# A change to a kernel

A Trainium2 kernel in Tile for eight cores. Each change is traced through the code before it is run; then its result is given, and at the end why.

## The inputs

From the reference program:

~~~python
kernel_name = 'mk_sandwich_d1_jaxref_r4_6f7050'
~~~

The reference program's inputs, by name, type and shape, before any split over the cores:

~~~text
L0_attn_x: bfloat16 [2, 2048, 256]
L0_attn_w_qkv: bfloat16 [256, 768]
L0_attn_w_proj: bfloat16 [256, 256]
L0_attn_q_gamma: bfloat16 [16]
L0_attn_q_beta: bfloat16 [16]
L0_attn_k_gamma: bfloat16 [16]
L0_attn_k_beta: bfloat16 [16]
L0_ffn_router_w: bfloat16 [8, 256]
L0_ffn_experts_bias: bfloat16 [8]
L0_ffn_w1: bfloat16 [8, 256, 512]
L0_ffn_w3: bfloat16 [8, 256, 512]
L0_ffn_w2: bfloat16 [8, 512, 256]
L0_ffn_sw1: bfloat16 [1, 256, 512]
L0_ffn_sw3: bfloat16 [1, 256, 512]
L0_ffn_sw2: bfloat16 [1, 512, 256]
~~~

## The kernel

This version passes the check below.

~~~python
import concourse.bass as bass
import concourse.tile as tile
from concourse import mybir
from concourse.masks import make_identity
from collections import defaultdict
from contextlib import ExitStack
F32 = mybir.dt.float32
BF = mybir.dt.bfloat16
HF = mybir.dt.float16
U32 = mybir.dt.uint32
I32 = mybir.dt.int32
ALU = mybir.AluOpType
ACTF = mybir.ActivationFunctionType
AX = mybir.AxisListType
ET = mybir.EngineType
EPS = 1e-5
P = 128
NB = 4
NT = 16
H = 16
D = 16
C = 256
E = 9
HID = 512
RSQRT_MAGIC = float(0x5F3759DF)
SAFE = 80.0
def input_shard_spec():
    return {"L0_attn_x": ("core_a", None, None)}
def kernel(tc, ins, outs):
    nc = tc.nc
    out = outs[0]
    x = ins["L0_attn_x"]
    V, S, G, PE, SY = nc.vector, nc.scalar, nc.gpsimd, nc.tensor, nc.sync
    with ExitStack() as ctx:
        const = ctx.enter_context(tc.sbuf_pool(name="const", bufs=1))
        work = ctx.enter_context(tc.sbuf_pool(name="work", bufs=2))
        small = ctx.enter_context(tc.sbuf_pool(name="small", bufs=4))
        ptp = ctx.enter_context(tc.sbuf_pool(name="ptp", bufs=4))
        pss = ctx.enter_context(tc.psum_pool(name="pss", bufs=2))
        psa = ctx.enter_context(tc.psum_pool(name="psa", bufs=1))
        psx = ctx.enter_context(tc.psum_pool(name="psx", bufs=3))
        pid = SY.partition_id()
        gq = const.tile([P, D], BF, name="gq")
        bq = const.tile([P, D], BF, name="bq")
        gk = const.tile([P, D], BF, name="gk")
        wqkv = const.tile([P, 2, 768], BF, name="wqkv")
        S.dma_start(out=gq[:], in_=ins["L0_attn_q_gamma"][:].partition_broadcast(P))
        S.dma_start(out=bq[:], in_=ins["L0_attn_q_beta"][:].partition_broadcast(P))
        S.dma_start(out=gk[:], in_=ins["L0_attn_k_gamma"][:].partition_broadcast(P))
        S.dma_start(out=wqkv[:], in_=ins["L0_attn_w_qkv"][:, :].rearrange("(c p) n -> p c n", p=P))
        xt = []
        for j in range(4):
            t = const.tile([P, 4, C], BF, name=f"x{j}")
            off = ((pid + j) % 4) * 512
            SY.dma_start(out=t[:], in_=x[0, bass.ds(off, 512), :].rearrange("(p n) d -> p n d", n=4))
            xt.append(t)
        ident = const.tile([P, P], BF, name="ident")
        make_identity(nc, ident[:])
        identh = const.tile([P, P], HF, name="identh")
        KT = const.tile([P, 4, 2048], HF, name="KT")
        QT = const.tile([P, 4, 4, 512], HF, name="QT")
        VA = const.tile([P, NT, H, D + 1], HF, name="VA")
        shift = const.tile([P, NB, H], HF, name="shift")
        kaug = [const.tile([P, H, 32], HF, name=f"kaug{i}") for i in range(4)]
        qaug = const.tile([P, H, 32], HF, name="qaug")
        nhalf = const.tile([P, 1], F32, name="nhalf")
        G.memset(nhalf[:], -0.5)
        for t in kaug + [qaug]:
            G.memset(t[:].bitcast(U32), 0)
        for t in kaug:
            G.memset(t[:, :, D], 1.0)
        G.memset(QT[:, 2].bitcast(U32), 0)
        G.memset(QT[:, 3].bitcast(U32), 0)
        iota8 = const.tile([P, 8], F32, name="iota8")
        G.iota(iota8[:], [[1, 8]], base=0, channel_multiplier=0, allow_small_or_imprecise_dtypes=True)
        ebias = const.tile([P, 8], BF, name="ebias")
        rw = const.tile([8, C], BF, name="rw")
        rwT = const.tile([P, 2, 8], HF, name="rwT")
        wp = const.tile([P, 2, C], BF, name="wp")
        w1 = const.tile([P, E, 2, HID], BF, name="w1")
        w3 = const.tile([P, E, 2, HID], BF, name="w3")
        w2 = const.tile([P, E, 4, C], BF, name="w2")
        SY.dma_start(out=wp[:], in_=ins["L0_attn_w_proj"][:, :].rearrange("(c p) n -> p c n", p=P))
        SY.dma_start(out=ebias[:], in_=ins["L0_ffn_experts_bias"][:].partition_broadcast(P))
        SY.dma_start(out=rw[:], in_=ins["L0_ffn_router_w"][:, :])
        for e in [8] + list(range(8)):
            if e == 8:
                a, b, c = ins["L0_ffn_sw1"][0, :, :], ins["L0_ffn_sw3"][0, :, :], ins["L0_ffn_sw2"][0, :, :]
            else:
                a, b, c = ins["L0_ffn_w1"][e, :, :], ins["L0_ffn_w3"][e, :, :], ins["L0_ffn_w2"][e, :, :]
            SY.dma_start(out=w1[:, e], in_=a.rearrange("(c p) h -> p c h", p=P))
            SY.dma_start(out=w3[:, e], in_=b.rearrange("(c p) h -> p c h", p=P))
            SY.dma_start(out=w2[:, e], in_=c.rearrange("(k p) d -> p k d", p=P))
        wcs = {k: const.tile([P, 2, 768], HF, name=k + "wc") for k in ("", "f")}
        pf = [""]
        def centre(lo):
            wc = wcs[pf[0]]
            src = wqkv[:, :, lo:lo + 256].rearrange("p c (h d) -> p c h d", d=D)
            mw = small.tile([P, 2, H], F32, name="mw")
            V.tensor_reduce(mw[:], src, AX.X, ALU.add)
            yield
            for c in range(2):
                V.scalar_tensor_tensor(wc[:, c, lo:lo + 256].rearrange("p (h d) -> p h d", d=D),
                                       mw[:, c].unsqueeze(2).broadcast_to([P, H, D]), -1.0 / D, src[:, c],
                                       ALU.mult, ALU.add)
        qab = const.tile([P, 2, D], F32, name="qab")
        qa, qb = qab[:, 0, :], qab[:, 1, :]
        flag = const.tile([P, 1], I32, name="flag")
        def q_affine():
            V.scalar_tensor_tensor(qa, gq[:], 0.25, gk[:], ALU.mult, ALU.mult)
            V.scalar_tensor_tensor(qb, bq[:], 0.25, gk[:], ALU.mult, ALU.mult)
            am = small.tile([P, 2], F32, name="am")
            V.tensor_reduce(am[:], qab[:], AX.X, ALU.max, apply_absolute_value=True)
            V.tensor_scalar(flag[:], am[:, 0:1], am[:, 1:2], SAFE / 32.0, ALU.add, ALU.is_gt)
            mb = small.tile([P, 1], F32, name="mb")
            V.tensor_scalar(mb[:], am[:, 0:1], am[:, 1:2], -16.0, ALU.add, ALU.mult)
            V.tensor_copy(shift[:].rearrange("p n h -> p (n h)"), mb[:].broadcast_to([P, NB * H]))
        def rsqrt(dst, v, shape):
            y = small.tile(shape, F32, name="ry")
            V.tensor_scalar(y[:].bitcast(I32), v.bitcast(I32), -0.5, RSQRT_MAGIC, ALU.mult, ALU.add)
            for it in range(2):
                a = small.tile(shape, F32, name="ra")
                V.scalar_tensor_tensor(a[:], y[:], -0.5, y[:], ALU.mult, ALU.mult)
                V.tensor_tensor(a[:], a[:], v, ALU.mult)
                last, y = y, None if it else small.tile(shape, F32, name="ry")
                V.scalar_tensor_tensor(dst if it else y[:], a[:], 1.5, last[:], ALU.add, ALU.mult)
        xh = {}
        def norm(tbs):
            k = len(tbs)
            mv = small.tile([P, k, 2], F32, name=f"xmv{k}")
            for i, tb in enumerate(tbs):
                st = small.tile([P, 6], F32, name="st")
                V.bn_stats(st[:], xt[tb // 4][:, tb % 4, :])
                V.bn_aggr(mv[:, i, :], st[:])
            ve = small.tile([P, k], F32, name=f"xve{k}")
            V.tensor_scalar(ve[:], mv[:, :, 1], EPS, None, ALU.add)
            rs = small.tile([P, k], F32, name=f"xrs{k}")
            G.tensor_tensor(rs[:], ve[:], nhalf[:].broadcast_to([P, k]), ALU.pow)
            yield
            for i, tb in enumerate(tbs):
                if i % 2 == 0:
                    xh[tb // 2] = work.tile([P, 2, C], HF, name=pf[0] + "xh", bufs=4)
                V.tensor_scalar(xh[tb // 2][:, i % 2, :], xt[tb // 4][:, tb % 4, :], mv[:, i, 0:1], rs[:, i:i + 1],
                                ALU.subtract, ALU.mult)
        xTs, kin, kss, kau = {}, {}, {}, {}
        def stA(pr):
            px = psx.tile([P, 2, 2, P], HF, name="x")
            for i in range(2):
                for c in range(2):
                    PE.transpose(px[:, c, i, :], xh[pr][:, i, c * P:(c + 1) * P], identh[:])
            if pr < 2:
                xT = const.tile([P, 2, 2, P], HF, name=f"{pf[0]}xTo{pr}")
            else:
                xT = work.tile([P, 2, 2, P], HF, name=pf[0] + "xT")
            yield
            V.tensor_copy(xT[:], px[:])
            xTs[pr] = xT
        def kv(pr, i):
            t = psx.tile([P, 512], F32, name="x")
            for c in range(2):
                PE.matmul(t[:], lhsT=xTs[pr][:, c, i, :], rhs=wcs[pf[0]][:, c, 256:768], start=c == 0, stop=c == 1)
            return t
        def evac_kv(pr, i, t):
            if i == 0:
                kin[pr] = work.tile([P, 2, C], HF, name=pf[0] + "kin")
            S.copy(kin[pr][:, i, :], t[:, :C])
            S.copy(VA[:, 2 * pr + i, :, :D], t[:, C:].rearrange("p (h d) -> p h d", d=D))
        def stB(pr, i):
            t = kv(pr, i)
            yield
            evac_kv(pr, i, t)
            if i == 0:
                kss[pr] = small.tile([P, 2, H], F32, name="kss")
            sq = work.tile([P, C], HF, name=pf[0] + "sq")
            G.tensor_tensor(sq[:], kin[pr][:, i, :], kin[pr][:, i, :], ALU.mult)
            V.tensor_reduce(kss[pr][:, i, :], sq[:].rearrange("p (h d) -> p h d", d=D), AX.X, ALU.add)
            if i == 1:
                knorm(pr)
        def kscale(eng, pr, i, rs):
            kau[pr] = kaug[2 * (pr % 2):2 * (pr % 2) + 2]
            eng.tensor_tensor(kau[pr][i][:, :, :D], kin[pr][:, i, :].rearrange("p (h d) -> p h d", d=D),
                              rs.unsqueeze(2).broadcast_to([P, H, D]), ALU.mult)
        def knorm(pr):
            v = small.tile([P, 2, H], F32, name="kv")
            V.tensor_scalar(v[:], kss[pr][:], 1.0 / D, EPS, ALU.mult, ALU.add)
            rs = small.tile([P, 2, H], F32, name="krs")
            rsqrt(rs[:], v[:], [P, 2, H])
            for i in range(2):
                kscale(G, pr, i, rs[:, i, :])
        def stC(pr, blocks=(0, 1)):
            pt = psx.tile([P, 4, len(blocks), P], HF, name="x")
            for k, i in enumerate(blocks):
                for g in range(4):
                    PE.transpose(pt[:, g, k, :], kau[pr][i][:, 4 * g:4 * g + 4, :].rearrange("p h d -> p (h d)"), identh[:])
            lo = (2 * pr + blocks[0]) * P
            return V.tensor_copy(KT[:, :, lo:lo + len(blocks) * P].rearrange("p g (i t) -> p g i t", t=P), pt[:])
        def qmm(n):
            pq = psx.tile([P, 512], F32, name="x")
            for c in range(2):
                PE.matmul(pq[:, :C], lhsT=xTs[n // 2][:, c, n % 2, :], rhs=wcs[pf[0]][:, c, :256], start=c == 0, stop=c == 1)
            return pq
        def qscale(n, pq, rq):
            q1 = work.tile([P, H, D], F32, name=pf[0] + "q1")
            V.tensor_tensor(q1[:], pq[:, :C].rearrange("p (h d) -> p h d", d=D),
                            qa.unsqueeze(1).broadcast_to([P, H, D]), ALU.mult)
            yield
            V.tensor_tensor(q1[:], q1[:], rq.unsqueeze(2).broadcast_to([P, H, D]), ALU.mult)
            V.tensor_tensor(qaug[:, :, :D], q1[:], qb.unsqueeze(1).broadcast_to([P, H, D]), ALU.add)
            V.tensor_copy(qaug[:, :, D], shift[:, n, :])
        def stQ(n):
            pq = qmm(n)
            yield
            sq = work.tile([P, C], F32, name=pf[0] + "sqq")
            S.activation(sq[:], pq[:, :C], ACTF.Square)
            rq = small.tile([P, H], F32, name="rq")
            sc = qscale(n, pq, rq[:])
            next(sc)
            ss = small.tile([P, H], F32, name="ssq")
            V.tensor_reduce(ss[:], sq[:].rearrange("p (h d) -> p h d", d=D), AX.X, ALU.add)
            vq = small.tile([P, H], F32, name="vq")
            V.tensor_scalar(vq[:], ss[:], 1.0 / D, EPS, ALU.mult, ALU.add)
            rsqrt(rq[:], vq[:], [P, H])
            finish(sc)
        def stQT(n, early=False):
            pt = psx.tile([P, 4, P], HF, name="x")
            for g in range(4):
                PE.transpose(pt[:, g, :], qaug[:, 4 * g:4 * g + 4, :].rearrange("p h d -> p (h d)"), identh[:])
            for r in range(4):
                rows = slice(32 * r, 32 * r + 32)
                if early and r % 2:
                    S.copy(QT[rows, r, :, n * P:(n + 1) * P], pt[rows])
                else:
                    V.tensor_copy(QT[rows, r, :, n * P:(n + 1) * P], pt[rows])
        def finish(gen):
            for _ in gen or ():
                pass
        avs, pts = {}, {}
        def qk(i, tiled):
            n, tb, p = i // 32, (i // 2) % 16, i % 2
            s = pss.tile([P, 1024], F32, name="s")
            if not tiled:
                for b in range(2):
                    PE.matmul(s[:, b * 512:(b + 1) * 512], lhsT=KT[:, 2 * p + b, tb * P:(tb + 1) * P],
                              rhs=QT[:, :, 2 * p + b, n * P:(n + 1) * P], start=True, stop=True)
                return s
            for k in range(4):
                for b in range(2):
                    r, g = (k + b) % 4, 2 * p + b
                    PE.matmul(s[:, b * 512 + r * P:b * 512 + (r + 1) * P],
                              lhsT=KT[32 * r:32 * r + 32, g, tb * P:(tb + 1) * P],
                              rhs=QT[32 * r:32 * r + 32, r, g, n * P:(n + 1) * P], start=True, stop=True)
            return s
        def av(i):
            pt = pts.pop(i)
            n, tb, p = i // 32, (i // 2) % 16, i % 2
            if i % 32 == 0:
                avs[n] = psa.tile([P, H, D + 1], F32, name="av")
            a = avs[n]
            for k in range(8):
                h = 8 * p + k
                PE.matmul(a[:, h, :], lhsT=pt[:, k * P:(k + 1) * P], rhs=VA[:, tb, h, :],
                          start=(i % 32 == 0 and k == 0), stop=(tb == NT - 1), skip_group_check=True)
        def ln_stats(src):
            st = small.tile([P, 6], F32, name="lst")
            V.bn_stats(st[:], src)
            mv = small.tile([P, 2], F32, name="lmv")
            V.bn_aggr(mv[:], st[:])
            ve = small.tile([P, 1], F32, name="ve")
            V.tensor_scalar(ve[:], mv[:, 1:2], EPS, None, ALU.add)
            rs = small.tile([P, 1], F32, name="lrs")
            G.tensor_tensor(rs[:], ve[:], nhalf[:], ALU.pow)
            return mv, rs
        blk = defaultdict(dict)
        def h_out(n):
            B, a = blk[n], avs[n]
            rec = small.tile([P, H], F32, name="rec")
            V.reciprocal(rec[:], a[:, :, D])
            B["o"] = work.tile([P, H, D], HF, name="o")
            V.tensor_tensor(B["o"][:], a[:, :, :D], rec[:].unsqueeze(2).broadcast_to([P, H, D]), ALU.mult)
        def h_oT(n):
            B = blk[n]
            po = psx.tile([P, 2, P], HF, name="x")
            for c in range(2):
                PE.transpose(po[:, c, :], B["o"][:, 8 * c:8 * c + 8, :].rearrange("p h d -> p (h d)"), identh[:])
            B["oT"] = work.tile([P, 2, P], HF, name="oT")
            V.tensor_copy(B["oT"][:], po[:])
        def h_proj(n):
            B = blk[n]
            pp = psx.tile([P, 512], F32, name="x")
            for c in range(2):
                PE.matmul(pp[:, :C], lhsT=B["oT"][:, c, :], rhs=wp[:, c, :], start=c == 0, stop=c == 1)
            mv, rs = ln_stats(pp[:, :C])
            t = work.tile([P, C], F32, name="t")
            V.tensor_scalar(t[:], pp[:, :C], mv[:, 0:1], rs[:], ALU.subtract, ALU.mult)
            x1 = work.tile([P, C], F32, name="x1", bufs=3)
            V.tensor_tensor(x1[:], t[:], xt[0][:, n, :], ALU.add)
            mv, rs = ln_stats(x1[:])
            xn = work.tile([P, C], HF, name="xn")
            V.tensor_scalar(xn[:], x1[:], mv[:, 0:1], rs[:], ALU.subtract, ALU.mult)
            B["x1"], B["xn"] = x1, xn
        def h_xT(n):
            B = blk[n]
            px = psx.tile([P, 2, P], HF, name="x")
            for c in range(2):
                PE.transpose(px[:, c, :], B["xn"][:, c * P:(c + 1) * P], identh[:])
            B["xT"] = work.tile([P, 2, P], HF, name="x2T")
            V.tensor_copy(B["xT"][:], px[:])
        def h_router(n):
            B = blk[n]
            pl = psx.tile([P, 512], F32, name="x")
            for i in range(2):
                PE.matmul(pl[:, :8], lhsT=B["xT"][:, i, :], rhs=rwT[:, i, :], start=i == 0, stop=i == 1)
            lg = small.tile([P, 8], F32, name="lg")
            V.tensor_tensor(lg[:], pl[:, :8], ebias[:], ALU.add)
            mx = small.tile([P, 8], F32, name="mx")
            V.max(mx[:], lg[:])
            ix = small.tile([P, 8], U32, name="ix")
            V.max_index(ix[:], mx[:], lg[:])
            dl = small.tile([P, 1], F32, name="dl")
            V.tensor_tensor(dl[:], mx[:, 0:1], mx[:, 1:2], ALU.subtract)
            ixf = small.tile([P, 2], F32, name="ixf")
            V.tensor_copy(ixf[:], ix[:, 0:2])
            B["dl"], B["ixf"] = dl, ixf
        def h_weights(n):
            B = blk[n]
            th0 = small.tile([P, 1], F32, name="th0")
            S.activation(th0[:], B["dl"][:], ACTF.Tanh, scale=0.5)
            wa = small.tile([P, 1], F32, name="wa")
            V.tensor_scalar(wa[:], th0[:], 1.0, 0.25, ALU.add, ALU.mult)
            wb = small.tile([P, 1], F32, name="wb")
            V.tensor_scalar(wb[:], wa[:], -1.0, 0.5, ALU.mult, ALU.add)
            cw1 = small.tile([P, 8], F32, name="cw1")
            V.tensor_scalar(cw1[:], iota8[:], B["ixf"][:, 0:1], wa[:], ALU.is_equal, ALU.mult)
            cw2 = small.tile([P, 8], F32, name="cw2")
            V.tensor_scalar(cw2[:], iota8[:], B["ixf"][:, 1:2], wb[:], ALU.is_equal, ALU.mult)
            B["cw"] = small.tile([P, 8], F32, name="cw")
            V.tensor_tensor(B["cw"][:], cw1[:], cw2[:], ALU.add)
        order = [8] + list(range(8))
        def m_half(n, ei, half, silu):
            B, e = blk[n], order[ei]
            gu = psx.tile([P, 2, 2, P], F32, name="x")
            for wi, w in enumerate((w1, w3)):
                for k in range(2):
                    hb = 2 * half + k
                    for c in range(2):
                        PE.matmul(gu[:, wi, k, :], lhsT=w[:, e, c, hb * P:(hb + 1) * P], rhs=B["xT"][:, c, :],
                                  start=c == 0, stop=c == 1)
            yield
            if half == 0:
                B["h", ei] = work.tile([P, 4, P], BF, name="h", bufs=3)
            h = B["h", ei][:, 2 * half:2 * half + 2, :]
            th = work.tile([P, 2, P], F32, name="th", bufs=3)
            if silu:
                S.activation(th[:], gu[:, 0], ACTF.Silu)
                V.scalar_tensor_tensor(h, th[:], 2.0, gu[:, 1], ALU.mult, ALU.mult)
            else:
                S.activation(th[:], gu[:, 0], ACTF.Tanh, scale=0.5)
                sg = work.tile([P, 2, P], F32, name="sg", bufs=3)
                V.scalar_tensor_tensor(sg[:], th[:], 1.0, gu[:, 0], ALU.add, ALU.mult)
                V.tensor_tensor(h, sg[:], gu[:, 1], ALU.mult)
        def m_down(n, ei):
            B, e = blk[n], order[ei]
            h = B.pop(("h", ei))
            py = psx.tile([P, 512], F32, name="x")
            for k in range(4):
                PE.matmul(py[:, :C], lhsT=h[:, k, :], rhs=w2[:, e, k, :], start=k == 0, stop=k == 3)
            if ei == 0:
                B["acc"] = work.tile([P, C], F32, name="acc")
                V.tensor_scalar(B["acc"][:], py[:, :C], 0.5, None, ALU.mult)
            else:
                V.scalar_tensor_tensor(B["acc"][:], py[:, :C], B["cw"][:, e:e + 1], B["acc"][:], ALU.mult, ALU.add)
        def m_final(n):
            B = blk[n]
            mv, rs = ln_stats(B["acc"][:])
            t = work.tile([P, C], F32, name="t")
            V.tensor_scalar(t[:], B["acc"][:], mv[:, 0:1], rs[:], ALU.subtract, ALU.mult)
            mine = work.tile([P, C], BF, name="mine")
            V.tensor_tensor(mine[:], t[:], B["x1"][:], ALU.add)
            every = work.tile([P, 8, C], BF, name="every", bufs=4)
            with tc.collective(replica_groups=[list(range(8))], shared_outs=[every[:]], sems=1) as cc:
                (recv,) = cc.sems
                cc.remote_dma_broadcast_einops(every[:], mine[:], remote_sem=recv, repeat="R p f -> S p R f")
                cc.wait_inc(recv, 16, acquire=[every[:]])
            SY.dma_start(out=out[:, :, :].flatten().rearrange("(r p n d) -> n p r d", r=8, p=P, n=4)[n], in_=every[:])
        def router_w():
            prw = psx.tile([P, 2, 8], BF, name="x")
            for c in range(2):
                PE.transpose(prw[:, c, :], rw[:, c * P:(c + 1) * P], ident[:8, :8])
            V.tensor_copy(rwT[:], prw[:])
        def true_max():
            pf[0] = "f"
            G.memset(shift[:], 0.0)
            G.memset(VA[:, :, :, D], 1.0)
            finish(centre(256))
            finish(centre(0))
            S.copy(wcs["f"][:, :, 512:], wqkv[:, :, 512:])
            for j in range(4):
                finish(norm([4 * j + i for i in range(4)]))
                for pr in (2 * j, 2 * j + 1):
                    finish(stA(pr))
                    finish(stB(pr, 0))
                    finish(stB(pr, 1))
                    stC(pr)
            for n in range(NB):
                finish(stQ(n))
                stQT(n)
            mxs = const.tile([P, NB, H, 2], F32, name="mxs")
            for n in range(NB):
                for h in range(H):
                    g, r = h // 4, h % 4
                    for c in range(2):
                        s = pss.tile([P, 1024], F32, name="s")
                        for k in range(2):
                            lo = c * 1024 + k * 512
                            PE.matmul(s[:, k * 512:(k + 1) * 512], lhsT=QT[32 * r:32 * r + 32, r, g, n * P:(n + 1) * P],
                                      rhs=KT[32 * r:32 * r + 32, g, lo:lo + 512], start=True, stop=True)
                        V.tensor_reduce(mxs[:, n, h, c:c + 1], s[:], AX.X, ALU.max)
            mx1 = const.tile([P, NB, H], F32, name="mx1")
            V.tensor_reduce(mx1[:], mxs[:], AX.X, ALU.max)
            V.tensor_scalar(shift[:], mx1[:], -1.0, None, ALU.mult)
            pf[0] = ""
            for d in (xh, xTs, kin, kss, kau):
                d.clear()
        total = NB * 32
        with tc.manual_schedule(engines={ET.PE, ET.Activation, ET.DVE}):
            V.tensor_copy(identh[:], ident[:])
            for r in range(2):
                V.memset(QT[:, r].bitcast(U32), 0)
            warm = const.tile([P, 1], F32, name="warm")
            S.activation(warm[:], nhalf[:], ACTF.Sqrt, scale=-1.0)
            q_affine()
            far = nc.values_load(flag[0:1, 0:1], engines=(ET.PE, ET.Activation, ET.DVE, ET.Pool), min_val=0, max_val=1)
            with tc.If(far > 0):
                true_max()
            S.copy(wcs[""][:, :, 512:], wqkv[:, :, 512:])
            n0, n1, ck, cq = norm([0, 1]), norm([2, 3]), centre(256), centre(0)
            next(n0)
            finish(ck)
            finish(n0)
            a0, a1, a2 = stA(0), stA(1), stA(2)
            next(a0)
            next(cq)
            finish(a0)
            finish(cq)
            k0, k1, pq = kv(0, 0), kv(0, 1), qmm(0)
            next(n1)
            sq0 = work.tile([P, 3, C], F32, name="sq0", bufs=1)
            ss0 = small.tile([P, 3, H], F32, name="ss0")
            v0 = small.tile([P, 3, H], F32, name="v0")
            rs0 = small.tile([P, 3, H], F32, name="rs0")
            for i, t in enumerate((k0, k1, pq)):
                S.activation(sq0[:, i, :], t[:, :C], ACTF.Square)
            evac_kv(0, 0, k0)
            evac_kv(0, 1, k1)
            G.memset(VA[:, :, :, D], 1.0)
            for i in range(2):
                V.tensor_reduce(ss0[:, i, :], sq0[:, i, :].rearrange("p (h d) -> p h d", d=D), AX.X, ALU.add)
            sc = qscale(0, pq, rs0[:, 2, :])
            next(sc)
            V.tensor_reduce(ss0[:, 2, :], sq0[:, 2, :].rearrange("p (h d) -> p h d", d=D), AX.X, ALU.add)
            V.tensor_scalar(v0[:], ss0[:], 1.0 / D, EPS, ALU.mult, ALU.add)
            S.activation(v0[:], v0[:], ACTF.Sqrt)
            S.activation(warm[:], nhalf[:], ACTF.Exp)
            V.reciprocal(rs0[:], v0[:])
            kscale(G, 0, 1, rs0[:, 1, :])
            kscale(V, 0, 0, rs0[:, 0, :])
            finish(sc)
            stC(0, (0,))
            stQT(0, True)
            last = stC(0, (1,))
            finish(n1)
            next(a1)
            finish(a1)
            b10, b11 = stB(1, 0), stB(1, 1)
            next(b10)
            next(b11)
        with tc.manual_schedule(engines={ET.PE, ET.Activation}):
            side = defaultdict(list)
            def at(step, f, *a):
                side[step].append(lambda: f(*a))
            posts = [b10, b11]
            with tc.issue_after(last.ins):
                finish(norm([4, 5, 6, 7]))
            gate = [last]
            def later_norm(tbs):
                with tc.issue_after(gate[0].ins):
                    finish(norm(tbs))
            def keep_c(m):
                gate[0] = stC(m)
            at(0, stA, 2)
            at(2, stB, 2, 0)
            at(2, keep_c, 1)
            at(3, stB, 2, 1)
            at(1, stA, 3)
            at(6, keep_c, 2)
            for m in range(3, 8):
                if m % 2 == 0:
                    at(max(0, 4 * m - 18), later_norm, [2 * m + i for i in range(4)])
                if m > 3:
                    at(4 * m - 11, stA, m)
                at(4 * m - 9 + (m == 3), stB, m, 0)
                at(4 * m - 8 + (m == 3), stB, m, 1)
                at(4 * m - 2, keep_c, m)
            at(24, router_w)
            for n, st in ((1, 21), (2, 48), (3, 80)):
                at(st, stQ, n)
                at(st + 6, stQT, n)
            end = 0
            for n in range(NB):
                b = 32 * (n + 1)
                at(b, h_out, n)
                at(b + 1, h_oT, n)
                at(b + 2, h_proj, n)
                at(b + 8, h_xT, n)
                at(b + 9, h_router, n)
                at(b + 11, h_weights, n)
                for k in range(18):
                    st = b + 10 + (k * 32 // 18 if n < NB - 1 else k)
                    at(st, m_half, n, k // 2, k % 2, st >= total)
                    if k % 2 == 1:
                        at(st + 3, m_down, n, k // 2)
                at(st + 4, m_final, n)
                end = max(end, st + 5)
            tiled = lambda i: False
            s_next = qk(0, tiled(0))
            ready = []
            for i in range(end):
                if i < total:
                    s_cur = s_next
                    if i + 1 < total:
                        s_next = qk(i + 1, tiled(i + 1))
                    pts[i] = ptp.tile([P, 1024], BF, name="pt")
                    S.activation(pts[i][:], s_cur[:], ACTF.Exp)
                for g in posts:
                    finish(g)
                posts = []
                while ready and (ready[0] % 32 or i >= ready[0] + 2):
                    av(ready.pop(0))
                if i < total:
                    ready.append(i)
                    if i == total - 1:
                        while ready:
                            av(ready.pop(0))
                for f in side[i]:
                    g = f()
                    if g is not None:
                        next(g)
                        posts.append(g)
~~~

## The check

Each version is built for the chip and then run in the instruction-level simulator with its race detector on. The run must end, and the outputs must be finite and agree with the reference within bounds. A version can fail by a data race, a semaphore race, a deadlock, NaN or inf, wrong values, a read of memory that it has not written, or a refusal by the build. The simulator fills memory that was never written with NaN and refuses most reads of bytes that still belong to an earlier tile. Tile gives a tile its slot at its first write; tiles of one tag take their slots in the order in which the code first writes them, while other ready work may be reordered; a deadlock over slots is found when the kernel is built.

## Change 1, to the kernel above

~~~diff
--- before.py
+++ after.py
@@ -521,7 +521,7 @@
                         at(st + 3, m_down, n, k // 2)
                 at(st + 4, m_final, n)
                 end = max(end, st + 5)
-            tiled = lambda i: False
+            tiled = lambda i: i >= 36
             s_next = qk(0, tiled(0))
             ready = []
             for i in range(end):
~~~

### Trace

1. The diff has one hunk. `tiled = lambda i: False` becomes `tiled = lambda i: i >= 36`. Calls to `qk(i, ...)` with i from 36 to 127 now take the second body. That body touches the PSUM tag "s" (`pss`, bufs=2, 4 KiB or two banks per tile), reads `KT` and `QT` in 32-row slices, and issues eight matmuls instead of two. No new tile, tag, semaphore or shape of a tile appears.

2. Which call switches first? `qk(0, tiled(0))` passes False. In the loop, `s_next = qk(i + 1, tiled(i + 1))` at i=35 makes the call with 36: n = 36//32 = 1, tb = 18 % 16 = 2, p = 0. The last call is 127: n=3, tb=15, p=1. Calls 0 to 35 are unchanged.

3. Do the new matmuls cover the whole tile that Exp reads? For b=0, r = k % 4 runs 0,1,2,3. For b=1, r = (k+1) % 4 runs 1,2,3,0. The columns `b * 512 + r * P` are therefore 0,128,256,384 and 640,768,896,512, each 128 wide. All 1024 columns are written once over 128 partitions, so `S.activation(pts[i][:], s_cur[:], ACTF.Exp)` finds no hole.

4. Are the values the same? The untiled form contracts 128 rows of `KT[:, g, ...]` with `QT[:, :, g, ...]`, whose r-th block is zero except in rows 32r to 32r+31: `stQT` writes only `QT[rows, r, :, ...]` and the memsets clear the rest. The tiled form contracts just those 32 rows with block r. Output column block b*4+r means head 4g+r = 8p+4b+r, which matches `h = 8 * p + k` in `av`. For i=127, p=1, b=1, r=3 gives head 15, k=7. The results agree.

5. Are the operands legal? Both SBUF slices begin at 32r, thus 0, 32, 64 or 96, and both are HF. The output begins at partition 0 and is 128 columns of fp32 inside one bank. The Trainium skill's TensorE page gives these start partitions for row tiles. The same 32-row slices already occur in `true_max`, which is built too.

6. Who writes the bytes before the read? `QT` block n=1 comes from `stQT` at step 27, n=2 at 54 and n=3 at 86; the first uses are at steps 31, 63 and 95. `KT` is complete at step 26 (`keep_c` for m=7 at 4*7-2). All precede the reads in program order, and Tile tracks the dependencies. From call 36 on the zero blocks are simply no longer read.

7. Do four `start=True` writes in one bank spoil one another? Each clears the bank's written bits but no data, each column block has one matmul only, and nothing accumulates afterwards. The PSUM page states that only bits are cleared, so the earlier blocks stay readable. This closes.

8. Can different row tiles write one bank at the same time? The PSUM page warns that they collide and that software must synchronize them. The order is (r0,bank0), (r1,bank1), (r1,bank0), (r2,bank1), (r2,bank0), (r3,bank1), (r3,bank0), (r0,bank1). Adjacent matmuls of different rows always go to different banks. Two writes to one bank are two places apart: matmul 0 and matmul 2 are separated by matmul 1, which uses the same row group r1 as matmul 2, so matmul 2 must follow it through those rows. Matmul 1 and matmul 3 are separated by matmul 2, which shares r1 with matmul 1, and the TensorE page says matmuls start and end in program order. The line `r, g = (k + b) % 4, 2 * p + b` thus leaves only pairs in distinct banks overlapping. What remains is whether a detector demands an explicit wait there; that cannot be settled from the lines.

9. Does a slot or schedule cycle arise? `s` is still taken once per step in the same order and released by Exp. PE's manual order keeps the call sites. `s_next` for i+1 uses the slot freed by Exp of i-1, as before. No new wait is created in the other direction.

10. Values, coverage, operands and slots close. The riskiest new access is the writing of one bank from four row groups; the rotation `(k + b) % 4` closes it, with some doubt over a stricter bank check. The forecast is a pass, with a bank conflict as the main alternative.

Verdict before the run: it passes the check (chance of passing: 70 in 100).

### Result

The version failed with a data race.

~~~text
concourse.bass_interp.WorkerRaceCondition: Worker process crashed during simulation: 1 (exit code 1), 2 (exit code 1), 3 (exit code 1), 4 (exit code 1), 5 (exit code 1), 6 (exit code 1), 7 (exit code 1), 8 (exit code 1)
Worker 1 raised bass_rust.PsumBankConflict: PSUM bank conflict (core 0): PE WRITE(s_2455) and the earlier PE WRITE(s_2455) both use PSUM bank 0, partitions 0-31, and nothing orders them: the earlier instruction is PE instruction #982 and engine PE is only synchronized with PE instructions through #940. PSUM collision: two Tensor Engine matmuls from different row tiles (stationary operands at SBUF partitions 0 and 32, tiling mode 32x128) write the same PSUM bank quadrant (partitions 0-127 and 0-127) without ordering. The PE array runs different row tiles of one tiling mode concurrently; on trn2 [cut]
Prior Instruction I-2456 :  PE Matmult wait:S[Activation_88]>=114 out=[dt.float32@s_2455_set:[[1024, 128], [1, 128]]] in=[dt.float16@QT_140_set+128:[[8192, 32], [1, 128]], dt.float16@KT_139_set+256:[[8192, 32], [1, 128]]] start_tensor_calc=True stop_tensor_calc=True tile_size=(32, 128) tile_position=(0, 0) ldweights=False  layer=timed_kernel
Current Instruction I-2458 :  PE Matmult out=[dt.float32@s_2455_set+128:[[1024, 128], [1, 128]]] in=[dt.float16@QT_140_set+264320:[[8192, 32], [1, 128]], dt.float16@KT_139_set+262400:[[8192, 32], [1, 128]]] start_tensor_calc=True stop_tensor_calc=True tile_size=(32, 128) tile_position=(32, 0) ldweights=False  layer=timed_kernel
Prior Instruction Traceback:
File "kernel.py", line 531, in kernel
s_next = qk(i + 1, tiled(i + 1))
File "kernel.py", line 249, in qk
PE.matmul(s[:, b * 512 + r * P:b * 512 + (r + 1) * P],
~~~

## Trying a fix

I-2456 and I-2458 are the `b=0` matmuls of `qk(36, True)` for k=0 and k=1: `KT` column 256 is tb=2, `QT` column 128 is n=1. They write `s` columns 0 and 128, one bank, from row tiles 0 and 32. The earlier is PE #982, while PE is synchronized only through #940. `r, g = (k + b) % 4, 2 * p + b` alternates banks, yet puts all four row tiles into each; the changed `tiled` enables it. Queue order does not order row tiles, as the Trainium skill's PSUM page warns. Each bank needs one row tile. With the eight PSUM banks taken, regrouping heads supplies that: `r = 2 * p + b`, `g = k`. `av` must then read column block k as head 4*(k%4) + 2*p + k//4. `true_max` already keeps one row per `s`.

~~~diff
--- before.py
+++ after.py
@@ -246,6 +246,6 @@
             for k in range(4):
                 for b in range(2):
-                    r, g = (k + b) % 4, 2 * p + b
-                    PE.matmul(s[:, b * 512 + r * P:b * 512 + (r + 1) * P],
+                    r, g = 2 * p + b, k
+                    PE.matmul(s[:, b * 512 + g * P:b * 512 + (g + 1) * P],
                               lhsT=KT[32 * r:32 * r + 32, g, tb * P:(tb + 1) * P],
                               rhs=QT[32 * r:32 * r + 32, r, g, n * P:(n + 1) * P], start=True, stop=True)
@@ -258,5 +258,5 @@
             a = avs[n]
             for k in range(8):
-                h = 8 * p + k
+                h = 4 * (k % 4) + 2 * p + k // 4 if tiled(i) else 8 * p + k
                 PE.matmul(a[:, h, :], lhsT=pt[:, k * P:(k + 1) * P], rhs=VA[:, tb, h, :],
                           start=(i % 32 == 0 and k == 0), stop=(tb == NT - 1), skip_group_check=True)
~~~

Each bank of `s` now gets four matmuls from one row tile, and reuse of a slot still waits for its Exp, which waited for the matmuls. Steps 36 and 37 form a whole pair, so every `tb` still gives each of the 16 heads once; call 32 still starts `av` at head 0. No tile, byte or bank is added. The remaining risk is a second conflict between small and full tiles, which seems unlikely. Chance of passing: 92 in 100.

The patched version passed the check.

The pass bears out one row tile per bank and, since the outputs agree, the matching head map in `av`. The patch cures the fault; the patched version was not run on a chip. It keeps tiling from call 36 but gives up four row tiles per step for two. Where the try says "as the Trainium skill's PSUM page warns", what that page gives is that different row tiles cannot access a bank together and that software must synchronize them; that queue order does not do this is the message's "nothing orders them". The try's "Each bank needs one row tile" is too strict: a wait between the row tiles of a bank would also satisfy the rule. No other place needs mending.

## Why change 1 failed

The rule that decides the case is on the Trainium skill's PSUM page: two row tiles may not access one bank at the same time, and software must keep them apart. Before the change each bank of an `s` tile in `qk` got a single matmul over all 128 rows, and its slot was reused only after Exp had read it. The page measures error 1004 or wrong sums for such writes; whether the same-row matmul between them spaces them enough on a chip is not run.

The trace in hindsight. Step 8 reached the right pairs and listed the eight row and bank combinations correctly, then closed them wrongly. It said that matmul 2 "must follow" matmul 1 through its row group and that matmuls "start and end in program order", and inferred that two writes to one bank are kept apart. Following matmul 1 does not make matmul 2 wait for matmul 0's writes to complete. The code showed it beforehand: no wait stands between k=0 and k=1, while `(k + b) % 4` changes the row tile inside each bank.

Step 8 left the need for an explicit wait unsettled, and step 10 still ranked the pass first. Its statement that the rotation `(k + b) % 4` "closes it" is false for the same reason: the rotation keeps only adjacent matmuls of different row tiles in different banks. Step 5 used `true_max` for build legality only. There both matmuls of an `s` tile share one r and write separate banks, and `V.tensor_reduce` reads the tile before its slot is reused; the patched version brings the first half of that pattern, one row tile per bank, into `qk`. Steps 2 to 4, 6, 7 and 9 hold.

To carry over. When a matmul is split into row tiles, list for each PSUM bank which start partitions of the stationary operand write it; two different ones of one tiling mode that write the same 32-partition quadrant of it with no wait or explicit drain between them are a conflict, whatever the queue order or the rotation.
